# A change to a kernel

A Trainium2 kernel in raw Bass for eight cores. Each change is traced through the code before it is run; then its result is given, and at the end why.

## The inputs

From the reference program:

~~~python
kernel_name = 'mk_xattn_ffn_d2_seqx_r4_23f0f0'
~~~

The reference program's inputs, by name, type and shape, before any split over the cores:

~~~text
x: float32 [2, 1024, 256]
ctx_1024: float32 [2, 64, 256]
L0_xattn_Wq: float32 [256, 512]
L0_xattn_Wk: float32 [256, 512]
L0_xattn_Wv: float32 [256, 512]
L0_xattn_Wo: float32 [512, 256]
L0_xattn_bo: float32 [256]
L0_ffn_W1: float32 [8, 1024, 256]
L0_ffn_b1: float32 [8, 1024]
L0_ffn_W2: float32 [8, 256, 1024]
L0_ffn_b2: float32 [8, 256]
L1_xattn_Wq: float32 [256, 256]
L1_xattn_Wk: float32 [256, 256]
L1_xattn_Wv: float32 [256, 256]
L1_xattn_Wo: float32 [256, 256]
L1_ffn_gamma_x: float32 [256]
L1_ffn_gamma_slot: float32 [256]
L1_ffn_slot_embeds: float32 [8, 128, 256]
L1_ffn_w1: float32 [256, 1024]
L1_ffn_w2: float32 [1024, 256]
~~~

## The kernel

This version passes the check below. Parts that the changes do not touch are left out, as marked.

~~~python
import numpy as np
import concourse.bass as bass
from concourse import mybir
from contextlib import ExitStack
F32 = mybir.dt.float32
F32R = mybir.dt.float32r
ALU = mybir.AluOpType
ACT = mybir.ActivationFunctionType
AXX = mybir.AxisListType.X
CORES = 8
P = 128
BATCH, TOKENS, D = 2, 1024, 256
TILES = TOKENS // P
GROUPS = CORES // BATCH
GT = TOKENS // GROUPS
KT = D // P
KEYS = 64
H0, DH0 = 8, 64
WK = KEYS // GROUPS
H1, DH1 = 16, 16
PAIRS = H1 // 2
PC = 2 * DH1
INTER = 1024
OC = INTER // P
SLOTS = 1024
SM = SLOTS // P
CS = 2 * P
# ... lines 28 to 72 stand in the diff
PAIR_USERS = [(s[0][0], s[1]) for s in STEPS if s[0] == "T" or s[0] == "L" and s[1] != 3 or s[0] == "L_part" and s[2] == 0]
PAIR_OF = {u: ((n + 1) % 3) for n, u in enumerate(PAIR_USERS)}
PAIR_BEFORE = {u: PAIR_USERS[n - 3] if n >= 3 else None for n, u in enumerate(PAIR_USERS)}
PAIR_BANK = (2, 4, 6)
assert [PAIR_OF[u] for u in (("L", 0), ("L", 1), ("L", 2), ("L", 7), ("T", 6), ("T", 7))] == [1, 2, 0, 1, 2, 0]
PACK = {"ident": P, "ctx": KT * P, "pe": KT * KEYS, "mask_k": P, "mask_v": PC, "gx": KT, "gs": KT, "b1": GROUPS * OC}
def build(nc, x, packed, wq0T, wk0, wv0, wo0, bo, fw, fb2, wkv1T, wqo1T, slot, w1, w2, out):
    es = ExitStack()
    with es:
        base = 1152
        KB = 1024
        def place(name, cols, kb, dt=F32):
            return nc.alloc_sbuf_tensor_at(name, [P, cols], dt, offset=base + int(kb * KB))
        def sem(name):
            return es.enter_context(nc.semaphore(name))
# ... lines 88 to 102 left out
        vw_f = place("vw_f", GROUPS * D, 73)
# ... lines 104 to 107 left out
        z0 = place("z0", GROUPS * D, 133)
        z = [place(f"z{i}", D, 199 + i) for i in range(2)]
        z_hi = [place(f"z_hi{i}", D, 201 + i, F32R) for i in range(2)]
        z_lo = [place(f"z_lo{i}", D, 203 + i, F32R) for i in range(2)]
        probs = place("probs", 2 * P, 209)
        pT_hi = place("pT_hi", 2 * P, 210, F32R)
        pT_lo = place("pT_lo", 2 * P, 211, F32R)
# ... lines 115 to 122 stand in the diff
        q_lo = [place(f"q_lo{i}", KT * GT, kb, F32R) for i, kb in enumerate((193, 173))]
        o_hi = place("o_hi", KT * GT, 195, F32R)
        o_lo = place("o_lo", KT * GT, 197, F32R)
        lnx, xT_hi, xT_lo = {}, {}, {}
# ... lines 127 to 131 left out
        wk0s = place("wk0s", KT * 512, 29)
        wv0s = place("wv0s", KT * 512, 33)
        wq0s = place("wq0s", 4 * D, 37)
        wo0s = place("wo0s", 4 * D, 41)
# ... lines 136 to 146 stand in the diff
        slot_s = place("slot_s", SM * D, 183)
        own_l = place("own_l", SM * GT, 214)
        top = place("top", GT, 163)
        diag = place("diag", GT, 164)
# ... lines 151 to 171 left out
        at = 0
# ... lines 173 to 177 left out
        at = 0
# ... lines 179 to 185 left out
        psum = es.enter_context(nc.psum_tensor("psum", [P, 8 * 512], F32))
        bank = [psum[:, i * 512:(i + 1) * 512] for i in range(8)]
# ... lines 188 to 190 left out
        def pair(u):
            b = 0 if u == ("L", 3) else PAIR_BANK[PAIR_OF[u]]
            return psum[:, b * 512:(b + 2) * 512]
        in_pack, in_k0, in_v0, in_q0, in_o0, in_bo, in_b2, in_kv1, in_qo, in_slot = (
# ... lines 195 to 207 stand in the diff
        xT_psum, xT_hid, xT_lod = sem("xT_psum"), sem("xT_hi_done"), sem("xT_lo_done")
        bn_done, st_ready, fl_done, ve_ready, rs_ready, ln_ready = {}, {}, sem("fl_done"), {}, {}, {}
        for ch in "ABCD":
            bn_done[ch] = sem(f"bn_done{ch}")
            st_ready[ch] = sem(f"st_ready{ch}")
            ve_ready[ch] = sem(f"ve_ready{ch}")
            rs_ready[ch] = sem(f"rs_ready{ch}")
            ln_ready[ch] = sem(f"ln_ready{ch}")
        x_ready = {"B": sem("x1_ready"), "C": sem("x2_ready"), "D": sem("x3_ready")}
        xn_hid, xn_lod = sem("xn_hi_done"), sem("xn_lo_done")
        (sc_psum, mx_done, e_in, e_out, sm_done, rc_done, p_ready, pT_psum, pT_hid, pT_lod, a_out, w_used, c_hid, c_lod, z_prod, z_step,
         z_hid, z_lod, b_out) = (sem(n) for n in (
             "sc_psum", "mx_done", "e_in", "e_out", "sm_done", "rc_done", "p_ready", "pT_psum", "pT_hi_done", "pT_lo_done", "a_out",
             "w_used", "c_hi_done", "c_lo_done", "z_prod", "z_step", "z_hi_done", "z_lo_done", "b_out"))
        (q_psum, q_hid, q_lod, s_psum, s_sig, o_part, o_hid, o_lod, c_out) = (sem(n) for n in (
             "q_psum", "q_hi_done", "q_lo_done", "s_psum", "s_sig", "o_part", "o_hi_done", "o_lo_done", "c_out"))
        (l_own, top_done, top_psum, top_neg, diag_done, spread_psum, own_shift, own_exp, sum_step, sum_psum) = (sem(n) for n in (
# ... lines 225 to 228 left out
        (h_psum, g_act, g_hi, g_lo, p_part, pr_hid, pr_lod, e2_hid, e2_lod, y_psum, y_rec, y_ready) = (sem(n) for n in (
# ... lines 230 to 233 left out
        def f(ap):
            return ap.bitcast(F32)
        def split3(outp, lhs, rhs, start, stop):
            nc.tensor.matmul(outp, lhs[0], rhs[1], start=start, stop=False, skip_group_check=True)
            nc.tensor.matmul(outp, lhs[1], rhs[0], start=False, stop=False, skip_group_check=True)
            return nc.tensor.matmul(outp, lhs[0], rhs[0], start=False, stop=stop, skip_group_check=True)
        def both(hi, lo, start, n):
            return hi[:, start:start + n], lo[:, start:start + n]
        def xT_dst(ch, g):
            tiles = (xTD_hi, xTD_lo) if ch == "D" else (xT_hi[ch], xT_lo[ch])
            s = slice(g * GT, (g + 1) * GT) if ch == "D" else slice(0, GT)
# ... lines 245 to 254 stand in the diff
            was = PAIR_BEFORE[u]
            if was is None:
                return
            if was[0] == "L":
# ... lines 259 to 263 left out
        def _(sp):
            def load_w(g, k):
                part = slice(k * 4 * D, (k + 1) * 4 * D)
                if g >= 2:
                    sp.wait_ge(w_used, 4 * (g - 2) + k + 1)
                    sp.wait_ge(z_prod, 4 * (g - 2) + k + 1)
                sp.dma_start(w12r[g % 2][:, part], fw[g, k]).then_inc(in_w[g % 2][k], 16)
            def load_x(g):
                sp.dma_start(xg(g), x[g]).then_inc(in_x[g], 16)
            def load_pack():
                sp.dma_start(pack[:, :], packed).then_inc(in_pack, 16)
            def load_q0():
                sp.dma_start(wq0s[:, :], wq0T).then_inc(in_q0, 16)
            def load_b2():
                sp.wait_ge(consts, 3)
                sp.dma_start(z0[0:1, :], fb2).then_inc(in_b2, 16)
            def load_kv1():
                sp.dma_start(wkv1s[:, :], wkv1T).then_inc(in_kv1, 16)
            def load_qo():
# ... lines 283 to 315 stand in the diff
            sp.wait_ge(c_out, GROUPS)
            sp.dma_start(w1_f[:, :], w1).then_inc(in_ew1, 16)
            ov = out.rearrange("(t p) d -> t p d", p=P)
            for u in range(2):
                sp.wait_ge(y_ready, u + 1)
                sp.dma_start(ov[u, :, :], y[u][:, :]).then_inc(out_done, 16)
            sp.wait_ge(out_done, 32)
        @block.gpsimd
        def _(pool):
            g_ = nc.gpsimd
            g_.memset(ones[:, :], 1.0).then_inc(consts, 1)
            g_.memset(vB[:, :], 0.0).then_inc(consts, 1)
            g_.memset(z0[:, :], 0.0).then_inc(consts, 1)
            g_.memset(sc["mhalf"], -0.5).then_inc(consts, 1)
            pool.wait_ge(consts, 4)
            def bias(g, k):
# ... lines 332 to 339 left out
            def bias_sum(g, i):
# ... lines 341 to 353 left out
            def rstd(ch, g):
# ... lines 355 to 359 left out
            def zsplit(g):
                pool.wait_ge(z_hid, g + 1)
                g_.tensor_tensor(z_lo[g % 2][:, :], z[g % 2][:, :], f(z_hi[g % 2][:, :]), ALU.subtract).then_inc(z_lod, 1)
            def se_scale():
# ... lines 364 to 366 left out
                g_.tensor_tensor(sc["rss"], sc["ss"], sc["mhalf"], ALU.pow).then_inc(slot_rs, 1)
                pool.wait_ge(slot_rs, 2)
                g_.tensor_scalar(sc["rss"], sc["rss"], float(D) ** 0.5, None, ALU.mult).then_inc(slot_rs, 1)
                pool.wait_ge(slot_rs, 3)
                for i in range(2):
                    rows = slot_s[:, i * (4 * D):(i + 1) * (4 * D)].rearrange("p (m n) -> p m n", m=4)
                    g_.tensor_tensor(rows, rows, sc["rss"][:, 4 * i:4 * i + 4].unsqueeze(2).to_broadcast([P, 4, D]), ALU.mult).then_inc(slot_ready, 1)
            def normed(ch, g):
                pool.wait_ge(xn_hid, g + 1)
                part = slice(g * 2 * D, (g + 1) * 2 * D)
                g_.tensor_tensor(xn_lo[:, part], lnx["D"][:, :], f(xn_hi[:, part]), ALU.subtract).then_inc(xn_lod, 1)
            def heads_v():
                pool.wait_ge(vw_hid, 1)
                g_.tensor_tensor(vw_lo[:, :], vw_f[:, :], f(vw_hi[:, :]), ALU.subtract).then_inc(vw_lod, 1)
            def wqo():
                pool.wait_ge(wqo_hid, 1)
                g_.tensor_tensor(wqo_lo[:, :], wqo_f[:, :], f(wqo_hi[:, :]), ALU.subtract).then_inc(wqo_lod, 1)
# ... lines 384 to 393 stand in the diff
                pool.wait_ge(sum_step, 1)
# ... lines 395 to 401 stand in the diff
        @block.scalar
        def _(act):
            a_ = nc.scalar
            for dst, src, there in ((wk0s, wk0, in_k0), (wv0s, wv0, in_v0), (wo0s, wo0, in_o0)):
                act.dma_start(dst[:, :], src).then_inc(there, 16)
            act.dma_start(bo_s[:, :], bo.to_broadcast([P, D])).then_inc(in_bo, 16)
            def copy(dst, src, done):
                a_.activation(dst, src, ACT.Copy).then_inc(done, 1)
            xT_used = {"A": sc_psum, "B": b_out, "C": q_psum}
            def xT(ch, g):
# ... lines 412 to 415 left out
            def keys():
# ... lines 417 to 420 left out
            def heads_k():
# ... lines 422 to 426 left out
            def heads_v():
                act.wait_ge(vwf_done, 2)
                copy(vw_hi[:, :], vw_f[:, :], vw_hid)
            def softmax(g):
                act.wait_ge(e_in, g + 1)
                a_.activation(probs[:, :], probs[:, :], ACT.Exp, scale=DH0 ** -0.5).then_inc(e_out, 1)
            def probsT(g):
# ... lines 434 to 437 left out
            def l1_keys():
                act.wait_ge(kc_made, 1)
                copy(kc_hi[:, :], kc_f[:, :], kc_hid)
            def wqo():
                act.wait_ge(in_qo, 16)
                copy(wqo_hi[:, :], wqo_f[:, :], wqo_hid)
            def csplit(g):
# ... lines 445 to 447 left out
                copy(c_hi[g % 2][:, :], bank[5], c_hid)
            def zsplit(g):
# ... lines 450 to 452 left out
                copy(z_hi[g % 2][:, :], z[g % 2][:, :], z_hid)
            def squares(i):
                act.wait_ge(in_slot, 16)
                for m in range(4 * i, 4 * i + 4):
                    last = a_.activation(sq[:, m * D:(m + 1) * D], slot_s[:, m * D:(m + 1) * D], ACT.Square, accum_out=sc["ss"][:, m:m + 1])
                last.then_inc(slot_sq, 1)
            def se(q):
# ... lines 460 to 476 stand in the diff
                act.wait_ge(s_psum, n + 1)
                if g >= 1:
                    act.wait_ge(o_part, 2 * g - 1 + j // 2)
                a_.activation(sig[j][:, :], bank[6 + j % 2], ACT.Sigmoid, scale=DH1 ** -0.5).then_inc(s_sig, 1)
            def val(g, ct):
                act.wait_ge(o_part, 2 * g + 2)
                copy(o_hi[:, :], bank[3], o_hid)
            def normed(ch, g):
                act.wait_ge(ln_ready["D"], 2 * g + 2)
                copy(xn_hi[:, g * 2 * D:(g + 1) * 2 * D], lnx["D"][:, :], xn_hid)
            def logits(m):
# ... lines 488 to 490 left out
                a_.activation(ef[m % 3][:, :], pair(("L", m)), ACT.Exp, bias=sc["ncol"][:, m:m + 1],
                              accum_out=sc["zcol"][:, m:m + 1]).then_inc(l_exp, 1)
                copy(own_l[:, m * GT:(m + 1) * GT], pair(("L", m))[:, 0:GT], l_own)
                act.wait_ge(l_rec, m + 1)
                a_.activation(ef[m % 3][:, :], ef[m % 3][:, :], ACT.Copy, scale=sc["rcol"][:, m:m + 1]).then_inc(l_norm, 1)
            def weights_T(m):
# ... lines 497 to 507 left out
            def w2_(i):
                act.wait_ge(in_ew2, 16)
                copy(quarters(w2_hi, i), quarters(w2_f, i), w2_hid)
            def hidden(c, j):
# ... lines 512 to 516 left out
            def expert(c, j):
                if j == 3:
                    act.wait_ge(p_part, 4 * c + 4)
                    copy(quarters(pr_hi, c), bank[0], pr_hid)
            def spread(i):
                act.wait_ge(own_shift, i + 1)
                half = own_l[:, i * 4 * GT:(i + 1) * 4 * GT]
                a_.activation(half, half, ACT.Exp).then_inc(own_exp, 1)
            def own_split(i):
                act.wait_ge(own_exp, i + 1)
                half = slice(i * 4 * GT, (i + 1) * 4 * GT)
# ... lines 528 to 534 stand in the diff
                    steps[name](*which)
                if (name, *which) == ("softmax", GROUPS - 1):
                    a_.activation(sc["warm"][:, 0:1], ones[:, 0:1], ACT.Sigmoid).then_inc(warmed, 1)
                if (name, *which) == ("S_out", 2):
                    a_.activation(sc["warm"][:, 1:2], ones[:, 0:1], ACT.Gelu).then_inc(warmed, 1)
        @block.vector
        def _(dve):
            v_ = nc.vector
            def low(dst, src, hi, done):
                v_.tensor_tensor(dst, src, f(hi), ALU.subtract).then_inc(done, 1)
            def stats(ch, g):
# ... lines 546 to 553 left out
            def aggr(ch, g):
# ... lines 555 to 566 left out
            def normed(ch, g):
# ... lines 568 to 576 left out
            def xT(ch, g):
# ... lines 578 to 582 left out
            def keys():
# ... lines 584 to 586 left out
            def values():
                dve.wait_ge(consts, 2)
                dve.wait_ge(v0_psum, 1)
                for par in range(2):
                    rows = slice(DH0 * par, DH0 * (par + 1))
                    v_.tensor_copy(vB[rows, :].rearrange("p (n r j) -> p n r j", r=2, j=WK)[:, :, par, :],
                                   bank[1][rows, 0:4 * KEYS].rearrange("p (n j) -> p n j", j=WK)).then_inc(vB_done, 1)
            def heads_k():
# ... lines 595 to 602 left out
            def heads_v():
# ... lines 604 to 611 left out
            def scores_max(g):
# ... lines 613 to 616 left out
            def scores(g):
# ... lines 618 to 621 left out
            def softmax_sum(g):
# ... lines 623 to 626 left out
            def softmax_rec(g):
# ... lines 628 to 631 left out
            def softmax(g):
                dve.wait_ge(rc_done, g + 1)
                v_.tensor_tensor(pv, pv, wide(sc["rc"]), ALU.mult).then_inc(p_ready, 1)
            def probsT(g):
                dve.wait_ge(pT_hid, g + 1)
                low(pT_lo[:, :], bank[3][:, 0:2 * P], pT_hi[:, :], pT_lod)
            def attend(g):
                dve.wait_ge(a_out, g + 1)
                residual("B", g, 6)
            def l1_keys():
                dve.wait_ge(l1_psum, 1)
                v_.tensor_tensor(kc_f[:, :].rearrange("p (c h s) -> p c h s", c=KT, h=2),
                                 bank[7][:, 0:KT * KEYS].rearrange("p (c s) -> p c s", c=KT).unsqueeze(2).to_broadcast([P, KT, 2, KEYS]),
                                 packs["mask_k"].rearrange("p (h s) -> p h s", h=2).unsqueeze(1).to_broadcast([P, KT, 2, KEYS]),
                                 ALU.mult).then_inc(kc_made, 1)
                dve.wait_ge(kc_hid, 1)
                low(kc_lo[:, :], kc_f[:, :], kc_hi[:, :], kc_lod)
            def l1_values():
                dve.wait_ge(l1_psum, 2)
                v_.tensor_tensor(vc[:, :].rearrange("p (m n) -> p m n", n=PC), bank[7][:, 0:D].rearrange("p (m n) -> p m n", n=PC),
                                 packs["mask_v"].unsqueeze(1).to_broadcast([P, PAIRS, PC]), ALU.mult).then_inc(vc_made, 1)
            def csplit(g):
                dve.wait_ge(c_hid, g + 1)
                low(c_lo[g % 2][:, :], bank[5], c_hi[g % 2][:, :], c_lod)
            def ffn(g):
                dve.wait_ge(b_out, g + 1)
                residual("C", g, 4)
            def se_scale():
                v_.tensor_tensor(sc["gg"], packs["gx"], packs["gs"], ALU.mult).then_inc(gg_ready, 1)
            def se(q):
# ... lines 662 to 671 stand in the diff
            def val(g, ct):
                dve.wait_ge(o_hid, g + 1)
                low(o_lo[:, :], bank[3], o_hi[:, :], o_lod)
            def proj(g):
                dve.wait_ge(c_out, g + 1)
                residual("D", g, 3)
            def logits(m):
                dve.wait_ge(l_psum, m + 1)
                v_.tensor_reduce(sc["ncol"][:, m:m + 1], pair(("L", m)), AXX, ALU.max, negate=True).then_inc(l_max, 1)
                dve.wait_ge(l_exp, m + 1)
                v_.reciprocal(sc["rcol"][:, m:m + 1], sc["zcol"][:, m:m + 1]).then_inc(l_rec, 1)
            def weights_T(m):
# ... lines 684 to 693 left out
            def hidden(c, j):
# ... lines 695 to 701 left out
            def expert(c, j):
# ... lines 703 to 705 left out
            def own_top():
                dve.wait_ge(l_own, SM)
                v_.tensor_reduce(top[:, :], own_l[:, :].rearrange("p (m n) -> p n m", m=SM), AXX, ALU.max).then_inc(top_done, 1)
            def own_topT():
# ... lines 710 to 712 left out
                for u in range(2):
                    v_.tensor_scalar(diag[:, u * P:(u + 1) * P], ident, sc["nrow"][:, u:u + 1], None, ALU.mult).then_inc(diag_done, 1)
            def spread(i):
                dve.wait_ge(spread_psum, 1)
                half = own_l[:, i * 4 * GT:(i + 1) * 4 * GT].rearrange("p (m n) -> p m n", m=4)
                v_.tensor_tensor(half, half, bank[7][:, 0:GT].unsqueeze(1).to_broadcast([P, 4, GT]), ALU.add).then_inc(own_shift, 1)
            def own_split(i):
                dve.wait_ge(e2_hid, i + 1)
                half = slice(i * 4 * GT, (i + 1) * 4 * GT)
                low(e2T_lo[:, half], own_l[:, half], e2T_hi[:, half], e2_lod)
            def own_sumT():
                dve.wait_ge(sum_psum, 1)
                v_.reciprocal(sc["rrow"], bank[6][:, 0:2]).then_inc(y_rec, 1)
            def finish():
                dve.wait_ge(y_rec, 1)
                for u in range(2):
                    dve.wait_ge(y_psum, u + 1)
                    v_.scalar_tensor_tensor(out=y[u][:, :], in0=y_bank[u][:, 0:D], scalar=sc["rrow"][:, u:u + 1],
# ... lines 731 to 737 stand in the diff
                if name in steps:
                    steps[name](*which)
        @block.tensor
        def _(pe_):
            mm = nc.tensor.matmul
            def xT(ch, g):
# ... lines 744 to 747 left out
                elif n == 1:
# ... lines 749 to 765 left out
            def warm():
# ... lines 767 to 769 left out
            def keys():
# ... lines 771 to 773 left out
            def values():
                pe_.wait_ge(in_v0, 16)
                project_ctx(1, wv0s, v0_psum)
            def heads_k():
                pe_.wait_ge(in_q0, 16)
                pe_.wait_ge(kT0_done, 1)
                for k in range(KT):
                    for h in range(H0):
                        par, i = h % 2, h // 2
                        rows = slice(DH0 * par, DH0 * (par + 1))
# ... lines 784 to 786 left out
            def heads_v():
                pe_.wait_ge(vB_done, 2)
                pe_.wait_ge(in_o0, 16)
                for g in range(GROUPS):
                    if g == 2:
                        pe_.wait_ge(a_lod, 4)
                    for ct in range(4):
                        rows, b = slice(PC * ct, PC * (ct + 1)), (ct * GROUPS + g) * 2 * WK
# ... lines 795 to 798 left out
            def l1_keys():
                pe_.wait_ge(in_kv1, 16)
                pe_.wait_ge(vwf_done, 1)
                for ct in range(KT):
                    for k in range(KT):
                        last = mm(bank[7][:, ct * KEYS:(ct + 1) * KEYS], wkv1s[:, 2 * k * D + ct * P:2 * k * D + (ct + 1) * P], ctx_s[:, k * P:k * P + KEYS],
                                  start=k == 0, stop=k == KT - 1, skip_group_check=True)
                last.then_inc(l1_psum, 1)
            def l1_values():
                pe_.wait_ge(kc_made, 1)
                for k in range(KT):
                    last = mm(bank[7][:, 0:D], ctx_s[:, k * P:(k + 1) * P], wkv1s[:, (2 * k + 1) * D:(2 * k + 2) * D], start=k == 0, stop=k == KT - 1,
                              skip_group_check=True)
                last.then_inc(l1_psum, 1)
            def se(q):
# ... lines 814 to 823 left out
            def scores(g):
# ... lines 825 to 834 left out
            def probsT(g):
# ... lines 836 to 841 left out
            def attend(g):
# ... lines 843 to 850 left out
            def fuse(g, k):
# ... lines 852 to 854 left out
                for c in (2 * k, 2 * k + 1):
                    w1c, w2c = (4 * k + c % 2) * D, (4 * k + 2 + c % 2) * D
                    for m in range(KT):
                        last = mm(bank[5][:, m * D:(m + 1) * D], w12r[g % 2][:, w1c + m * P:w1c + (m + 1) * P],
                                  w12r[g % 2][:, w2c:w2c + D], start=c == 0 and m == 0, stop=c == OC - 1 and m == KT - 1,
                                  skip_group_check=True)
                last.then_inc(w_used, 1)
            def ffn(g):
# ... lines 863 to 869 left out
                for u in range(2):
# ... lines 871 to 874 left out
                    last = mm(o, ones_r[:, :], z_hi[g % 2][:, :], start=False, stop=True, skip_group_check=True)
                last.then_inc(b_out, 1)
            def query(g):
                pe_.wait_ge(xT_lod, XT_TURN["C", g] + 1)
                if g == 0:
                    pe_.wait_ge(wqo_lod, 1)
                    pe_.wait_ge(e_in, GROUPS)
                else:
                    pe_.wait_ge(q_lod, g)
                for ct in range(KT):
                    for k in range(KT):
                        last = split3(bank[2][:, ct * GT:(ct + 1) * GT], both(wqo_hi, wqo_lo, 2 * k * D + ct * P, P),
# ... lines 887 to 913 stand in the diff
                if ct == 0:
                    if g == 0:
                        pe_.wait_ge(vc_made, 1)
                        pe_.wait_ge(pT_lod, GROUPS)
                    else:
                        pe_.wait_ge(x_ready["D"], g)
                for i in range(4):
                    m = 4 * ct + i
                    last = mm(bank[3][PC * i:PC * (i + 1), ct * GT:(ct + 1) * GT], vc[:, m * PC:(m + 1) * PC],
                              sig[m // 2][:, m % 2 * GT:(m % 2 + 1) * GT], start=True, stop=True, skip_group_check=True)
                last.then_inc(o_part, 1)
            def proj(g):
                pe_.wait_ge(o_lod, g + 1)
                for u in range(2):
                    for ct in range(KT):
                        last = split3(bank[3][:, u * D:(u + 1) * D], both(o_hi, o_lo, ct * GT + u * P, P),
                                      both(wqo_hi, wqo_lo, (2 * ct + 1) * D, D), ct == 0, ct == KT - 1)
                last.then_inc(c_out, 1)
            def logits(m, start, n):
                for k in range(KT):
                    last = split3(pair(("L", m))[:, start:start + n], both(se_hi, se_lo, k * SLOTS + m * P, P),
                                  both(xTD_hi, xTD_lo, k * TOKENS + start, n), k == 0, k == KT - 1)
                return last
            def L_part(m, g):
# ... lines 938 to 940 left out
                if (m, g) == (0, 0):
                    pe_.wait_ge(x_ready["C"], GROUPS)
# ... lines 943 to 953 left out
            def L(m):
# ... lines 955 to 960 left out
            def weights_T(m):
# ... lines 962 to 964 left out
                    last = nc.tensor.transpose(pair(("T", m))[:, t * P:(t + 1) * P], ef[m % 3][:, t * P:(t + 1) * P], ident)
# ... lines 966 to 978 left out
            def hidden(c, j):
# ... lines 980 to 992 left out
            def expert(c, j):
# ... lines 994 to 1004 left out
            def own_topT():
# ... lines 1006 to 1010 left out
            def spread():
                pe_.wait_ge(diag_done, 2)
                mm(bank[7][:, 0:GT], ones[:, :], diag[:, :], start=True, stop=True, skip_group_check=True).then_inc(spread_psum, 1)
            def own_sumT():
# ... lines 1015 to 1018 left out
            def combine(c):
# ... lines 1020 to 1030 left out
            steps = {"warm": warm, "keys": keys, "values": values, "heads_k": heads_k, "heads_v": heads_v, "xT": xT, "l1_keys": l1_keys, "l1_values": l1_values, "se": se, "scores": scores, "probsT": probsT, "attend": attend,
# ... lines 1032 to 1043 left out
def kernel(**inputs):
# ... lines 1045 to 1066 left out
    for core in range(CORES):
# ... lines 1068 to 1087 left out
    outp = nc.dram_tensor("out_0", (GT, D), F32, kind="ExternalOutput").ap()
# ... lines 1089 to 1092 left out
~~~

## The check

Each version is built for the chip and then run in the instruction-level simulator with its race detector on. The run must end, and the outputs must be finite and agree with the reference within bounds. A version can fail by a data race, a semaphore race, a deadlock, NaN or inf, wrong values, a read of memory that it has not written, or a refusal by the build. The simulator fills memory that was never written with NaN and refuses most reads of bytes that still belong to an earlier tile.

## Change 1, to the kernel above

~~~diff
--- before.py
+++ after.py
@@ -28,45 +28,43 @@
 CHUNKS = SLOTS // CS
 LN_EPS, NORM_EPS = 1e-5, 1e-12
 WARM_UP = 12
-STACKED = 2
 WPARTS = 4
 ORDER = """
-warm stats.A.0 rstd.A.0 ld_x.0 ld_pack ld_q0 rstd.A.1 aggr.A.0 normed.A.0 keys_out keys xT_out.A.0 ld_x.1 stats.A.1 xT.A.0
-heads_k bias.0.0 rstd.A.2 bias.0.1 aggr.A.1 heads_k_out ld_w.0.0 ld_x.2 values ld_w.0.1 values_out heads_v_lo ld_x.3 ld_w.0.2
-scores.0 fuse.0.0 bias.0.2 scores_max.0 bias.0.3 scores_out.0 softmax.0 heads_v stats.A.2 bias_sum.0.0 normed.A.1 ld_w.0.3
-aggr.A.2 softmax_sum.0 softmax_rec.0 heads_v_out softmax_out.0 xT.A.1 normed.A.2 xT.A.2 xT_out.A.1 scores.1 bias_sum.0.1
-probsT.0 scores_max.1 scores_out.1 attend.0 ld_slot probsT_out.0 fuse.0.1 ld_b2 scores.2 softmax_sum.1 attend_out.0 stats.B.0
-softmax_rec.1 rstd.A.3 ld_kv1 ld_w.1.2 softmax.1 ld_w.1.0 xT_out.A.2 stats.A.3 aggr.B.0 aggr.A.3 squares.0 softmax_out.1
-probsT.1 fuse.0.2 xT.A.3 zsplit.0 scores_max.2 ld_w.1.1 scores_out.2 rstd.B.0 softmax_sum.2 ld_qo attend.1 ld_w.2.1 se_scale
-bias.1.0 softmax_rec.2 probsT_out.1 normed.A.3 ld_w.1.3 normed.B.0 attend_out.1 xT.B.0 fuse.0.3 scores.3 softmax.2 squares.1
-ld_w.2.2 ld_w.2.3 l1_keys xT_out.A.3 bias.1.1 ffn.0 probsT.2 l1_values softmax_out.2 fuse.1.0 fuse.1.1 se.0 ld_w.2.0
-scores_max.3 xT_out.B.0 csplit.0 l1_keys_out fuse.1.2 ffn_out.0 stats.C.0 bias.1.2 softmax.3 attend.2 fuse.1.3 aggr.C.0 se.1
-scores_out.3 l1_values_out stats.B.1 rstd.C.0 xT.B.1 rstd.B.1 bias.1.3 fuse.2.0 bias_sum.1.0 xT.C.0 fuse.2.1 fuse.2.2
-aggr.B.1 normed.C.0 fuse.2.3 ld_w.3.3 se_out.0 probsT_out.2 bias_sum.1.1 normed.B.1 csplit.1 bias.2.0 probsT.3 ffn.1
-softmax_sum.3 ld_w.3.0 bias.2.1 se.2 attend.3 fuse.3.0 attend_out.2 query.0 xT_out.B.1 fuse.3.1 xT.B.2 softmax_rec.3 fuse.3.2
-stats.B.2 softmax_out.3 aggr.B.2 wqo xT.C.1 zsplit.1 bias.2.2 se.3 ffn.2 rstd.B.2 probsT_out.3 se_out.1 bias.2.3 csplit.2
-ffn_out.1 attend_out.3 wqo_lo query.1 bias_sum.2.0 xT_out.C.0 rstd.C.1 ld_w.3.1 bias_sum.2.1 stats.C.1 ld_w.3.2 aggr.C.1
-normed.B.2 stats.B.3 sig.0.0 se_out.2 sig.0.1 aggr.B.3 xT_out.B.2 query_out.0 zsplit.2 fuse.3.3 bias.3.0 normed.C.1
-xT_out.C.1 sig.0.2 sig.0.3 val.0.0 se_out.3 bias.3.1 val.0.1 ffn_out.2 stats.C.2 aggr.C.2 query_out.1 bias.3.2 xT.B.3
-normed.C.2 xT.C.2 sig_out.0.0 rstd.B.3 sig.1.0 sig_out.0.1 sig_out.0.2 sig.1.1 normed.B.3 proj.0 csplit.3 val.1.0 query.2
-sig_out.0.3 sig.1.2 ffn.3 val_out.0.1 sig.1.3 xT_out.B.3 rstd.C.2 xT_out.C.2 proj_out.0 sig_out.1.0 stats.D.0 bias.3.3
-sig_out.1.1 spread_keys bias_sum.3.0 sig.2.0 bias_sum.3.1 zsplit.3 query_out.2 rstd.D.0 rstd.C.3 aggr.D.0 val.1.1 ffn_out.3
-sig_out.1.2 sig.2.1 sig.2.2 sig.2.3 xT.C.3 proj.1 query.3 sig_out.1.3 sig_out.2.0 stats.C.3 aggr.C.3 val.2.0 val_out.1.1
-normed.C.3 xT.D.0 normed.D.0 sig_out.2.1 val.2.1 sig_out.2.2 xT_out.C.3 sig.3.0 proj_out.1 sig.3.1 sig.3.2 stats.D.1
-normed_out.D.0 aggr.D.1 proj.2 sig_out.2.3 query_out.3 xT_out.D.0 val_out.2.1 normed.D.1 sig.3.3 val.3.0 val.3.1 xT.D.1
-sig_out.3.0 L_part.0.0 proj_out.2 proj.3 sig_out.3.1 stats.D.2 L_part.1.0 rstd.D.1 L_part.0.1 sig_out.3.2 L_part.2.0
-normed_out.D.1 xT.D.2 w2.0 sig_out.3.3 aggr.D.2 val_out.3.1 rstd.D.2 normed.D.2 xT_out.D.1 L_part.1.1 xT.D.3 L_part.0.2
-L_part.0.3 w2.1 proj_out.3 normed_out.D.2 rstd.D.3 stats.D.3 L_part.1.2 aggr.D.3 normed.D.3 L_part.2.1 L_part.2.2 L_part.1.3
-L_part.2.3 xT_out.D.2 xT_out.D.3 L_out.0 T.0 L_out.1 L_out.2 L.3 T_out.0 T.1 L.4 T_out.1 w2.2 normed_out.D.3 L_out.3 L_out.4
-L.5 L_out.5 T_out.2 T.2 T_out.3 S.0 T.3 w2.3 S_out.0 L_out.6 L.6 w1.0 T_out.4 T.4 T.5 S.1 L.7 S.2 T_out.5 hidden.0.0 w1.1
-hidden.0.1 T.6 hidden.0.2 w1.2 w1.3 hidden.0.3 L_out.7 own_top T.7 hidden.1.0 expert.0.0 hidden.1.1 own_topT expert.0.1
-expert.0.2 spread hidden.1.2 hidden_out.0.0 hidden_out.0.1 S_out.1 hidden_out.0.2 hidden.1.3 expert.0.3 S_out.2
-hidden_out.0.3 T_out.6 hidden.2.0 hidden_out.1.0 S.3 expert.1.0 expert.1.1 own_sumT own_topT_out combine.0 T_out.7
-hidden_out.1.1 hidden_out.1.2 expert.1.2 hidden.2.1 spread_out.0 hidden.2.2 spread_out.1 expert.1.3 expert_out.0.3
-own_split.0 hidden.2.3 S_out.3 hidden.3.0 own_split.1 hidden_out.1.3 hidden_out.2.0 hidden_out.2.1 expert_out.1.3
-hidden_out.2.2 expert.2.0 expert.2.1 expert.2.2 hidden_out.2.3 hidden_out.3.0 hidden_out.3.1 expert_out.2.3 combine.1
-hidden.3.1 hidden_out.3.2 expert.2.3 hidden.3.2 hidden_out.3.3 expert_out.3.3 own_sumT_out finish hidden.3.3 expert.3.0
-expert.3.1 expert.3.2 expert.3.3 own_sum combine.2 combine.3
+ld_pack ld_q0 ld_x.0 ld_w.0.0 ld_x.1 ld_w.0.1 ld_w.0.2 ld_w.0.3 ld_x.2 ld_x.3 ld_b2 ld_kv1 ld_w.1.0 ld_w.1.1 ld_w.1.2 ld_w.1.3
+ld_qo ld_slot warm keys keys_out stats.A.0 aggr.A.0 rstd.A.0 values normed.A.0 fuse.0.0 ld_w.2.0 heads_k values_out stats.A.1
+aggr.A.1 heads_k_out bias.0.0 fuse.0.1 ld_w.2.1 xT.A.0 xT_out.A.0 rstd.A.1 heads_v normed.A.1 scores.0 heads_v_out
+scores_max.0 bias.0.1 fuse.0.2 ld_w.2.2 bias.0.2 scores_out.0 bias.0.3 bias_sum.0.0 bias_sum.0.1 stats.A.2 xT.A.1 fuse.0.3
+ld_w.2.3 aggr.A.2 stats.A.3 softmax.0 softmax_sum.0 xT_out.A.1 softmax_rec.0 heads_v_lo rstd.A.2 zsplit.0 l1_keys
+softmax_out.0 probsT.0 csplit.0 scores.1 probsT_out.0 wqo attend.0 fuse.1.0 ld_w.3.0 normed.A.2 scores_max.1 scores_out.1
+fuse.1.1 ld_w.3.1 attend_out.0 softmax.1 xT.A.2 aggr.A.3 bias.1.0 bias.1.1 bias.1.2 bias.1.3 stats.B.0 aggr.B.0 squares.0
+softmax_sum.1 l1_keys_out softmax_rec.1 softmax_out.1 xT_out.A.2 fuse.1.2 ld_w.3.2 squares.1 probsT.1 scores.2 rstd.A.3
+rstd.B.0 normed.B.0 probsT_out.1 xT.B.0 scores_max.2 scores_out.2 softmax.2 normed.A.3 softmax_sum.2 attend.1 fuse.1.3
+ld_w.3.3 xT_out.B.0 attend_out.1 stats.B.1 wqo_lo se_scale xT.A.3 softmax_rec.2 xT_out.A.3 ffn.0 aggr.B.1 bias_sum.1.0
+rstd.B.1 l1_values ffn_out.0 scores.3 csplit.1 softmax_out.2 stats.C.0 probsT.2 l1_values_out probsT_out.2 fuse.2.0
+scores_max.3 se.0 aggr.C.0 scores_out.3 softmax.3 normed.B.1 attend.2 rstd.C.0 normed.C.0 softmax_sum.3 xT.C.0 softmax_rec.3
+attend_out.2 xT_out.C.0 softmax_out.3 se_out.0 bias_sum.1.1 bias.2.0 xT.B.1 query.0 probsT.3 zsplit.1 xT_out.B.1 se.1 bias.2.1
+se_out.1 stats.B.2 bias.2.2 ffn.1 ffn_out.1 se.2 query_out.0 bias.2.3 bias_sum.2.0 stats.C.1 probsT_out.3 fuse.2.1 fuse.2.2
+aggr.C.1 rstd.C.1 aggr.B.2 rstd.B.2 fuse.2.3 se_out.2 normed.C.1 xT.C.1 normed.B.2 bias_sum.2.1 attend.3 xT_out.C.1 se.3
+attend_out.3 xT.B.2 query.1 csplit.2 se_out.3 bias.3.0 xT_out.B.2 sig.0.0 fuse.3.0 stats.B.3 zsplit.2 ffn.2 sig_out.0.0
+query_out.1 ffn_out.2 aggr.B.3 stats.C.2 aggr.C.2 bias.3.1 sig.0.1 bias.3.2 bias.3.3 fuse.3.1 sig_out.0.1 sig.0.2 sig_out.0.2
+fuse.3.2 sig.0.3 sig_out.0.3 val.0.0 rstd.C.2 normed.C.2 rstd.B.3 xT.C.2 sig.1.0 normed.B.3 xT_out.C.2 val.0.1 bias_sum.3.0
+fuse.3.3 xT.B.3 sig_out.1.0 val_out.0.1 xT_out.B.3 proj.0 proj_out.0 sig.1.1 csplit.3 bias_sum.3.1 query.2 stats.D.0 zsplit.3
+sig_out.1.1 sig.1.2 ffn.3 sig_out.1.2 sig.1.3 aggr.D.0 query_out.2 val.1.0 sig_out.1.3 sig.2.0 rstd.D.0 ffn_out.3 sig_out.2.0
+sig.2.1 stats.C.3 aggr.C.3 rstd.C.3 normed.D.0 val.1.1 normed.C.3 sig_out.2.1 normed_out.D.0 val_out.1.1 sig.2.2 sig_out.2.2
+sig.2.3 sig_out.2.3 xT.C.3 xT.D.0 xT_out.C.3 proj.1 query.3 proj_out.1 val.2.0 w2.0 xT_out.D.0 stats.D.1 w2.1 query_out.3
+aggr.D.1 val.2.1 val_out.2.1 rstd.D.1 w2.2 normed.D.1 sig.3.0 sig_out.3.0 sig.3.1 normed_out.D.1 sig_out.3.1 proj.2 sig.3.2
+sig_out.3.2 sig.3.3 proj_out.2 sig_out.3.3 stats.D.2 aggr.D.2 rstd.D.2 val.3.0 val.3.1 xT.D.1 val_out.3.1 xT_out.D.1
+normed.D.2 normed_out.D.2 proj.3 xT.D.2 L_part.0.0 proj_out.3 stats.D.3 L_part.1.0 aggr.D.3 L_part.0.1 rstd.D.3 xT_out.D.2
+L_part.2.0 normed.D.3 normed_out.D.3 xT.D.3 L_part.1.1 xT_out.D.3 L_part.0.2 L_part.0.3 L_part.1.2 L_part.2.1 L_part.2.2
+L_part.1.3 L_out.0 L_part.2.3 T.0 L_out.1 L_out.2 L.3 T_out.0 T.1 T_out.1 L_out.3 L.4 L_out.4 L.5 T.2 L_out.5 S.0 T_out.2 T.3
+T_out.3 w1.0 w1.1 S_out.0 L.6 T.4 L_out.6 T_out.4 w1.2 w1.3 S.1 T.5 T_out.5 L.7 S_out.1 L_out.7 T.6 own_top T_out.6 S.2
+hidden.0.0 hidden_out.0.0 own_topT T.7 T_out.7 hidden.0.1 hidden_out.0.1 hidden.0.2 hidden_out.0.2 hidden.0.3 own_topT_out
+S_out.2 S.3 spread w2.3 expert.0.0 expert.0.1 hidden_out.0.3 hidden.1.0 spread_out.0 spread_out.1 hidden_out.1.0 hidden.1.1
+expert.0.2 expert.0.3 hidden_out.1.1 expert_out.0.3 own_sum hidden.1.2 hidden_out.1.2 hidden.1.3 hidden_out.1.3 expert.1.0
+expert.1.1 expert.1.2 expert.1.3 hidden.2.0 expert_out.1.3 S_out.3 hidden_out.2.0 hidden.2.1 hidden_out.2.1 hidden.2.2
+hidden_out.2.2 hidden.2.3 own_split.0 hidden_out.2.3 expert.2.0 expert.2.1 hidden.3.0 hidden_out.3.0 expert.2.2 expert.2.3
+own_split.1 hidden.3.1 hidden_out.3.1 own_sumT expert_out.2.3 hidden.3.2 hidden_out.3.2 hidden.3.3 expert.3.0 own_sumT_out
+expert.3.1 expert.3.2 hidden_out.3.3 expert.3.3 combine.0 expert_out.3.3 combine.1 combine.2 combine.3 finish
 """
 STEPS = [tuple(int(part) if part.isdigit() else part for part in word.split(".")) for word in ORDER.split()]
 XT_TURN = {s[1:]: n for n, s in enumerate(s for s in STEPS if s[0] == "xT")}
@@ -115,8 +113,6 @@
         wqo_hi = place("wqo_hi", 2 * KT * D, 109, F32R)
         wqo_lo = place("wqo_lo", 2 * KT * D, 113, F32R)
         wqo_f = place("wqo_f", 2 * KT * D, 113)
-        kw = place("kw", PAIRS * P, 141, F32R)
-        q_stack = [place(f"q_stack{i}", PAIRS * GT, 145 + 8 * i, F32R) for i in range(2)]
         vc = place("vc", PAIRS * PC, 161)
         sig = [place(f"sig{i}", 2 * GT, 163 + 2 * i) for i in range(4)]
         q_hi = [place(f"q_hi{i}", KT * GT, kb, F32R) for i, kb in enumerate((191, 171))]
@@ -136,11 +132,9 @@
         wkv1s = place("wkv1s", KT * 2 * D, 45)
         kT0 = place("kT0", 4 * KEYS, 49)
         vB = place("vB", 2 * 4 * KEYS, 50)
-        kc_hi = place("kc_hi", KT * P, 137, F32R)
-        kc_lo = place("kc_lo", KT * P, 138, F32R)
-        kc_f = place("kc_f", KT * P, 138)
-        kz_hi = place("kz_hi", PAIRS * P, 179, F32R)
-        kz_lo = place("kz_lo", PAIRS * P, 175, F32R)
+        kc_hi = place("kc_hi", KT * P, 141, F32R)
+        kc_lo = place("kc_lo", KT * P, 142, F32R)
+        kc_f = place("kc_f", KT * P, 142)
         hcT = place("hcT", KT * KEYS, 139)
         bo_s = place("bo_s", D, 140)
         sq = place("sq", SM * D, 153)
@@ -195,13 +189,12 @@
             sem(n) for n in ("in_pack", "in_k0", "in_v0", "in_q0", "in_o0", "in_bo", "in_b2", "in_kv1", "in_qo", "in_slot"))
         in_x = [sem(f"in_x{i}") for i in range(GROUPS)]
         in_w = [[sem(f"in_w{i}_{k}") for k in range(WPARTS)] for i in range(2)]
-        q_in = [[sem(f"q_in{i}_{k}") for k in range(2)] for i in range(2)]
-        kw_in, in_ew1, in_ew2, out_done = (sem(n) for n in ("kw_in", "in_ew1", "in_ew2", "out_done"))
+        in_ew1, in_ew2, out_done = (sem(n) for n in ("in_ew1", "in_ew2", "out_done"))
         (consts, ones_done, hc_ready, k0_psum, v0_psum, kT0_done, vB_done, bo_done, a_psum, a_hid, a_lod, vw_psum, vwf_done,
-         vw_hid, vw_lod, l1_psum, kc_made, kc_hid, kc_lod, kz_zero, kz_done, vc_made, wqo_hid, wqo_lod) = (sem(n) for n in (
+         vw_hid, vw_lod, l1_psum, kc_made, kc_hid, kc_lod, vc_made, wqo_hid, wqo_lod) = (sem(n) for n in (
              "consts", "ones_done", "hc_ready", "k0_psum", "v0_psum", "kT0_done", "vB_done", "bo_done", "a_psum", "a_hi_done",
              "a_lo_done", "vw_psum", "vwf_done", "vw_hi_done", "vw_lo_done", "l1_psum", "kc_made", "kc_hi_done",
-             "kc_lo_done", "kz_zero", "kz_done", "vc_made", "wqo_hi_done", "wqo_lo_done"))
+             "kc_lo_done", "vc_made", "wqo_hi_done", "wqo_lo_done"))
         slot_sq, slot_rs, slot_ready, gg_ready, se_psum, se_hid, se_lod = (sem(n) for n in (
             "slot_sq", "slot_rs", "slot_ready", "gg_ready", "se_psum", "se_hi_done", "se_lo_done"))
         w1_hid, w1_lod, w2_hid, w2_lod, warmed = (sem(n) for n in ("w1_hi_done", "w1_lo_done", "w2_hi_done", "w2_lo_done", "warmed"))
@@ -245,10 +238,6 @@
             return [t[:, :].rearrange("p (k n) -> p k n", k=KT)[:, :, s] for t in tiles]
         def xT_bank(ch, g):
             return bank[XT_TURN[ch, g] % 2]
-        def kc_rows(t, i):
-            return t[PC * i:PC * (i + 1), :].rearrange("p (c n) -> p c n", c=KT)
-        def kz_rows(t, i):
-            return t[PC * i:PC * (i + 1), :].rearrange("p (c i n) -> p c i n", c=KT, i=4)[:, :, i, :]
         def quarters(t, q):
             return t[:, q * 512:(q + 1) * 512]
         def wait_pair(eng, u):
@@ -283,33 +272,12 @@
                 sp.dma_start(wqo_f[:, :], wqo1T).then_inc(in_qo, 16)
             def load_slot():
                 sp.dma_start(slot_s[:, :], slot).then_inc(in_slot, 16)
-            def l1_keys():
-                sp.wait_ge(kc_hid, 1)
-                sp.wait_ge(kc_lod, 1)
-                for i in range(4):
-                    for s, src in enumerate((kc_hi, kc_hi, kc_lo)):
-                        sp.dma_start(f(kw[PC * s:PC * (s + 1), :]).rearrange("p (c i n) -> p c i n", c=KT, i=4)[:, :, i, :],
-                                     f(src[PC * i:PC * (i + 1), :]).rearrange("p (c n) -> p c n", c=KT)).then_inc(kw_in, 16)
-            def query(g):
-                if g >= STACKED:
-                    return
-                sp.wait_ge(q_lod, g + 1)
-                if g == 1:
-                    sp.wait_ge(slot_sq, 2)
-                if g >= 2:
-                    sp.wait_ge(s_psum, 4 * (g - 1))
-                for i in range(4):
-                    for s, src in enumerate((q_lo[g % 2], q_hi[g % 2], q_hi[g % 2])):
-                        sp.dma_start(f(q_stack[g % 2][PC * s:PC * (s + 1), :]).rearrange("p (c i n) -> p c i n", c=KT, i=4)[:, :, i, :],
-                                     f(src[PC * i:PC * (i + 1), :]).rearrange("p (c n) -> p c n", c=KT)).then_inc(q_in[g % 2][i // 2], 16)
-            steps = {"ld_pack": load_pack, "ld_q0": load_q0, "ld_x": load_x, "ld_w": load_w, "ld_b2": load_b2, "ld_kv1": load_kv1, "ld_qo": load_qo, "ld_slot": load_slot,
-                     "l1_keys_out": l1_keys, "query_out": query}
+            steps = {"ld_pack": load_pack, "ld_q0": load_q0, "ld_x": load_x, "ld_w": load_w, "ld_b2": load_b2, "ld_kv1": load_kv1, "ld_qo": load_qo, "ld_slot": load_slot}
             for name, *which in STEPS:
                 if name in steps:
                     steps[name](*which)
             sp.wait_ge(se_lod, 4)
-            sp.wait_ge(kz_done, 8)
-            sp.wait_ge(kw_in, 12 * 16)
+            sp.wait_ge(l1_psum, 2)
             sp.wait_ge(z_step, 4 * GROUPS)
             sp.wait_ge(b_out, GROUPS)
             sp.dma_start(w2_f[:, :], w2).then_inc(in_ew2, 16)
@@ -384,10 +352,6 @@
             def w2_(i):
                 pool.wait_ge(w2_hid, i + 1)
                 g_.tensor_tensor(quarters(w2_lo, i), quarters(w2_f, i), f(quarters(w2_hi, i)), ALU.subtract).then_inc(w2_lod, 1)
-            def spread_keys():
-                pool.wait_ge(sc_psum, GROUPS)
-                for t in (kz_hi, kz_lo):
-                    g_.memset(f(t[:, :]), 0.0).then_inc(kz_zero, 1)
             def own_sum():
                 pool.wait_ge(own_exp, 2)
                 g_.tensor_tensor(part_sum[:, :], own_l[:, 0:4 * GT], own_l[:, 4 * GT:8 * GT], ALU.add).then_inc(sum_step, 1)
@@ -395,7 +359,7 @@
                 g_.tensor_tensor(part_sum[:, 0:2 * GT], part_sum[:, 0:2 * GT], part_sum[:, 2 * GT:4 * GT], ALU.add).then_inc(sum_step, 1)
                 pool.wait_ge(sum_step, 2)
                 g_.tensor_tensor(part_sum[:, 0:GT], part_sum[:, 0:GT], part_sum[:, GT:2 * GT], ALU.add).then_inc(sum_step, 1)
-            steps = {"heads_v_lo": heads_v, "wqo_lo": wqo, "spread_keys": spread_keys, "own_sum": own_sum, "bias": bias, "bias_sum": bias_sum, "rstd": rstd, "zsplit": zsplit, "se_scale": se_scale, "normed_out": normed, "w2": w2_}
+            steps = {"heads_v_lo": heads_v, "wqo_lo": wqo, "own_sum": own_sum, "bias": bias, "bias_sum": bias_sum, "rstd": rstd, "zsplit": zsplit, "se_scale": se_scale, "normed_out": normed, "w2": w2_}
             for name, *which in STEPS:
                 if name in steps:
                     steps[name](*which)
@@ -460,17 +424,10 @@
                 act.wait_ge(gg_ready, 1)
                 act.wait_ge(se_psum, q + 1)
                 a_.activation(quarters(se_hi, q), bank[7], ACT.Copy, scale=sc["gg"][:, q // 2:q // 2 + 1]).then_inc(se_hid, 1)
-            def spread_keys():
-                act.wait_ge(kz_zero, 2)
-                for i in range(4):
-                    copy(kz_rows(kz_hi, i), kc_rows(kc_hi, i), kz_done)
             def query(g):
                 act.wait_ge(q_psum, g + 1)
-                if g >= 2 + STACKED:
+                if g >= 2:
                     act.wait_ge(s_psum, 4 * (g - 1))
-                elif g >= 2:
-                    for half in range(2):
-                        act.wait_ge(q_in[g % 2][half], 6 * 16 * (g // 2))
                 copy(q_hi[g % 2][:, :], bank[2], q_hid)
             def sig_(g, j):
                 n = 4 * g + j
@@ -528,7 +485,7 @@
                 copy(e2T_hi[:, half], own_l[:, half], e2_hid)
             steps = {"keys_out": keys, "heads_k_out": heads_k, "heads_v_out": heads_v, "squares": squares,
                      "xT_out": xT, "softmax": softmax, "probsT_out": probsT, "l1_keys_out": l1_keys, "wqo": wqo, "csplit": csplit, "zsplit": zsplit,
-                     "se_out": se, "spread_keys": spread_keys, "query_out": query, "sig_out": sig_, "val_out": val, "normed_out": normed, "L_out": logits,
+                     "se_out": se, "query_out": query, "sig_out": sig_, "val_out": val, "normed_out": normed, "L_out": logits,
                      "T_out": weights_T, "S_out": slots, "w1": w1_, "w2": w2_, "hidden_out": hidden, "expert_out": expert, "spread_out": spread, "own_split": own_split}
             for name, *which in STEPS:
                 if name in steps:
@@ -662,10 +619,6 @@
                 dve.wait_ge(se_hid, q + 1)
                 v_.scalar_tensor_tensor(out=quarters(se_lo, q), in0=bank[7], scalar=sc["gg"][:, q // 2:q // 2 + 1],
                                         in1=f(quarters(se_hi, q)), op0=ALU.mult, op1=ALU.subtract).then_inc(se_lod, 1)
-            def spread_keys():
-                dve.wait_ge(kz_zero, 2)
-                for i in range(4):
-                    v_.tensor_copy(kz_rows(kz_lo, i), kc_rows(kc_lo, i)).then_inc(kz_done, 1)
             def query(g):
                 dve.wait_ge(q_hid, g + 1)
                 low(q_lo[g % 2][:, :], bank[2], q_hi[g % 2][:, :], q_lod)
@@ -731,7 +684,7 @@
                                             in1=xs[:, u * D:(u + 1) * D], op0=ALU.mult, op1=ALU.add).then_inc(y_ready, 1)
             steps = {"keys": keys, "values_out": values, "heads_k_out": heads_k, "heads_v_out": heads_v, "stats": stats, "aggr": aggr, "normed": normed, "xT_out": xT, "scores_max": scores_max, "scores_out": scores, "softmax_sum": softmax_sum, "softmax_rec": softmax_rec, "softmax_out": softmax, "probsT_out": probsT, "attend_out": attend,
                      "l1_keys_out": l1_keys, "l1_values_out": l1_values, "csplit": csplit, "ffn_out": ffn, "se_scale": se_scale, "se_out": se,
-                     "spread_keys": spread_keys, "query_out": query, "val_out": val, "proj_out": proj, "L_out": logits, "T_out": weights_T,
+                     "query_out": query, "val_out": val, "proj_out": proj, "L_out": logits, "T_out": weights_T,
                      "S_out": slots, "w1": w1_, "hidden_out": hidden, "expert_out": expert, "own_top": own_top, "own_topT_out": own_topT, "spread_out": spread, "own_split": own_split,
                      "own_sumT_out": own_sumT, "finish": finish}
             for name, *which in STEPS:
@@ -887,27 +840,22 @@
                                       tokens("C", k), k == 0, k == KT - 1)
                 last.then_inc(q_psum, 1)
             def sig_(g, j):
-                n = 4 * g + j
-                if g >= STACKED:
-                    pe_.wait_ge(q_lod, g + 1)
-                    pe_.wait_ge(kz_done, 8)
-                elif j < 2:
-                    pe_.wait_ge(q_in[g % 2][j], 6 * 16 * (g // 2 + 1))
-                if n == 0:
-                    pe_.wait_ge(kw_in, 12 * 16)
+                turn = 4 * g + j
+                pe_.wait_ge(q_lod, g + 1)
+                if turn == 0:
+                    pe_.wait_ge(kc_lod, 1)
                     pe_.wait_ge(x_ready["B"], GROUPS)
-                elif n == 1:
+                elif turn == 1:
                     pe_.wait_ge(se_lod, 4)
                 else:
-                    pe_.wait_ge(s_sig, n - 1)
-                for i in range(2):
-                    m = 2 * j + i
-                    if g >= STACKED:
-                        last = split3(bank[6 + j % 2][:, i * GT:(i + 1) * GT], both(kz_hi, kz_lo, m * P, P),
-                                      both(q_hi[g % 2], q_lo[g % 2], m // 4 * GT, GT), True, True)
-                        continue
-                    last = mm(bank[6 + j % 2][:, i * GT:(i + 1) * GT], kw[0:3 * PC, m * P:(m + 1) * P],
-                              q_stack[g % 2][0:3 * PC, m * GT:(m + 1) * GT], start=True, stop=True, skip_group_check=True)
+                    pe_.wait_ge(s_sig, turn - 1)
+                for n, (keys, q) in enumerate(((kc_hi, q_lo), (kc_lo, q_hi), (kc_hi, q_hi))):
+                    for i in range(2):
+                        m = 2 * j + i
+                        rows = slice(PC * (m % 4), PC * (m % 4 + 1))
+                        last = mm(bank[6 + j % 2][:, i * GT:(i + 1) * GT], keys[rows, m // 4 * P:(m // 4 + 1) * P],
+                                  q[g % 2][rows, m // 4 * GT:(m // 4 + 1) * GT], start=n == 0,
+                                  stop=n == 2, skip_group_check=True)
                 last.then_inc(s_psum, 1)
             def val(g, ct):
                 pe_.wait_ge(s_sig, 4 * g + 2 * ct + 2)
~~~

### Trace

1. The hunks in order.
   - `STACKED` is removed and `ORDER` rewritten. The same list drives all five queues, `XT_TURN` and `PAIR_USERS`.
   - `kw` and `q_stack` are removed.
   - `kc_hi` moves from 137 to 141, and `kc_lo`/`kc_f` from 138 to 142. `kz_hi` and `kz_lo` are removed.
   - Semaphores `q_in`, `kw_in`, `kz_zero` and `kz_done` are removed, along with the helpers `kc_rows` and `kz_rows`.
   - SP loses the DMA steps `l1_keys_out` and `query_out`. Its `w2` load now waits `l1_psum` 2 instead of `kz_done` and `kw_in`.
   - Pool, Activation and Vector lose `spread_keys`.
   - Activation `query` waits only `s_psum` for g >= 2.
   - PE `sig_` reads `kc_*` and `q_*` in 32-row slices, three terms per head pair, into bank 6 or 7.

2. `ORDER` and the pair assertion. The new users run L0, L1, L2, T0, T1, L4, L5, T2, T3, L6, T4, T5, L7, T6, T7; L.3 is excluded. With `(n + 1) % 3`, L0=1, L1=2, L2=0, L7 (n=12) =1, T6 (13) =2, T7 (14) =0. This matches the assertion `[1, 2, 0, 1, 2, 0]`.

3. Does any printed wait point forward in the new list?
   - `sig.0.0` waits `x_ready["B"]` 4; `attend_out.3` stands before it. It also waits `kc_lod` 1 (`l1_keys_out`) and `q_lod` 1 (`query_out.0`), both earlier.
   - `sig.0.1` waits `se_lod` 4; `se_out.3` stands earlier.
   - `query.0` waits `e_in` 4, met by `scores_out.3`, which is earlier.
   - `val.0.0` waits `pT_lod` 4, from `probsT_out.3`, earlier.
   - `ld_b2` waits `consts` 3, from memsets at the head of Pool.
   - `ld_w.2.0` needs `w_used` 1 and `z_prod` 1. The first comes from `fuse.0.0`; the `bias` body is left out. Behind it SP has only later weight loads, so nothing earlier is starved.

   The `xT` bodies are partly left out. No cycle shows in printed lines.

4. New `kc` addresses. Each tile is `[128, 256]` F32, 1 KiB: `kc_hi` at 141 to 142, `kc_lo` and `kc_f` at 142 to 143. `bo_s` occupies 140 to 141 and the removed `kw` held 141 to 145, so the named neighbours are clear. `kc_f` shares bytes with `kc_lo`: `kc_hi` is copied from `kc_f`, `kc_hid` is awaited, and then `low(kc_lo, kc_f, kc_hi)` subtracts in place, element onto the same element. That ordering is intact.

5. The `w2` load drops the waits that protected the old `kc` tiles. Does it now overwrite keys still in use? The `w2_f` placement is left out. The waits now there are `se_lod` 4, `l1_psum` 2 (raised by the matmuls on `wkv1s`/`ctx`), `z_step` (for `z0`) and `b_out`. The later `w1` load waits `c_out` 4, which follows every `sig`. Nothing printed puts `w2_f` on 141 to 143, so this stays open without counting as a fault.

6. Reuse of `q_hi[g % 2]`. For g=2, Activation waits `s_psum` 4, which `sig.0.3` brings; for g=3 it waits 8, from `sig.1.3`. PE `s_psum` rises once per `sig`, on its last matmul, and the Trainium skill's tensor-engine page has matmuls complete in program order. `q_lo` follows through `q_hid`. The DMA readers of `q_hi`/`q_lo` are gone with `q_in`, so their waits are not missed.

7. Reuse of score banks. `sig` turn 2 waits `s_sig` 1, so bank 6 has been read after turn 0. Turn 15 waits `s_sig` 14, so turn 13's bank 7 has been read. Turn 1 takes bank 7 after `se_lod` 4. PE against Activation is therefore guarded.

8. Now the matmuls inside one `sig`. Take g=0, j=0: bank 6. For `i=0`, m=0, `rows` = 0:32 and columns 0:256. For `i=1`, m=1, `rows` = 32:64 and columns 256:512. Both outputs cover all 128 partitions, because `keys[rows, m // 4 * P:(m // 4 + 1) * P]` has 128 columns. The issue order is:
   - n=0,i=0 (row tile 0)
   - n=0,i=1 (row tile 32)
   - n=1,i=0 (row tile 0)
   - n=1,i=1 (row tile 32)
   - n=2,i=0 (row tile 0)
   - n=2,i=1 (row tile 32)

   For j=1 the rows are 64:96 and 96:128 in bank 7; j=7//4 never arises, since m runs to 7 and m=4 returns to rows 0:32. Operand starts 0/32/64/96 are legal and both operands of each matmul share them.

9. Are consecutive row tiles kept apart? Queue order is all that stands between them; there is no semaphore between i=0 and i=1. The tensor-engine page says matmuls of distinct row groups run concurrently in the array, starting about 4 ns apart. The PSUM page of the Trainium skill says two TensorE writes from different row tiles into one bank at the same time are a collision, left to software; it measures error 1004 from four fp32 columns per matmul up. Here each writes 256 columns, in the same bank and the same four quadrants. Disjoint columns do not help, because the collision goes by bank and quadrant.

10. Did the removed form have this? The stacked path used `kw[0:3 * PC, ...]`, 96 rows from partition 0 for every m. The `kz` path used all 128 rows, zero padded. Both always start at row 0, so successive matmuls never sat in different row tiles. The change introduces the hazard, in the very first `sig` and in all 16.

11. Written bits as well. n=0,i=0 with `start=True` sets bits on columns 0:256. n=0,i=1 with `start=True` clears the whole bank's bits over those quadrants and sets only 256:512. n=1,i=0 (`start=False`) then finds its bits clear and overwrites, so `kc_hi*q_lo` is lost for even m. n=2 adds normally. i=1 keeps all three terms. `fuse` guards against exactly this with a single start per bank. The lost term is only the low-part correction of q, so the output error may or may not pass the bounds; the value is finite.

12. Weighing. The row-tile collision occurs in `sig.0.0` on every schedule and comes before any output comparison. The lost correction term is certain too, but its size is uncertain and it shows only at the end. No cycle or unwritten read was found. The forecast is a PSUM bank conflict between unordered writes of two row tiles, with wrong values as the second possibility.

Verdict before the run: it fails with a data race (chance of passing: 13 in 100).

### Result

The version failed with a data race.

~~~text
PsumBankConflict: PSUM bank conflict (core 0): PE WRITE(psum) and the earlier PE WRITE(psum) both use PSUM bank 6, partitions 0-31, and nothing orders them: the earlier instruction is PE instruction #303 and engine PE is only synchronized with PE instructions through #282. PSUM collision: two Tensor Engine matmuls from different row tiles (stationary operands at SBUF partitions 0 and 32, tiling mode 32x128) write the same PSUM bank quadrant (partitions 0-127 and 0-127) without ordering. The PE array runs different row tiles of one tiling mode concurrently; on trn2 this is NRT error 1004 (PSUM_COLLISION) at 4 or more fp32 columns per matmul and silently wrong sums at 1-2 columns.
Prior Instruction I-1693 :  PE Matmult wait:S[x1_ready]>=4 out=[dt.float32@psum_set+3072:[[4096, 128], [1, 256]]] in=[dt.float32r@q_lo0_92_set:[[512, 32], [1, 256]], dt.float32r@kc_hi_113_set:[[256, 32], [1, 128]]] start_tensor_calc=True stop_tensor_calc=False tile_size=(32, 128) tile_position=(0, 0) 
Current Instruction I-1694 :  PE Matmult out=[dt.float32@psum_set+3328:[[4096, 128], [1, 256]]] in=[dt.float32r@q_lo0_92_set+16384:[[512, 32], [1, 256]], dt.float32r@kc_hi_113_set+8192:[[256, 32], [1, 128]]] start_tensor_calc=True stop_tensor_calc=False tile_size=(32, 128) tile_position=(32, 0) 
~~~

## Trying a fix

Steps 8 to 10 found this fault: I-1693 and I-1694 are `sig.0.0`'s n=0 matmuls for i=0 and i=1. The repair tried here finishes one row tile before the other starts, by a completion count. Grouping the three terms per head pair makes one wait enough and also cures step 11.

~~~diff
--- before.py
+++ after.py
@@ -190,5 +190,5 @@
         in_x = [sem(f"in_x{i}") for i in range(GROUPS)]
         in_w = [[sem(f"in_w{i}_{k}") for k in range(WPARTS)] for i in range(2)]
-        in_ew1, in_ew2, out_done = (sem(n) for n in ("in_ew1", "in_ew2", "out_done"))
+        in_ew1, in_ew2, out_done, s_half = (sem(n) for n in ("in_ew1", "in_ew2", "out_done", "s_half"))
         (consts, ones_done, hc_ready, k0_psum, v0_psum, kT0_done, vB_done, bo_done, a_psum, a_hid, a_lod, vw_psum, vwf_done,
          vw_hid, vw_lod, l1_psum, kc_made, kc_hid, kc_lod, vc_made, wqo_hid, wqo_lod) = (sem(n) for n in (
@@ -850,8 +850,11 @@
                 else:
                     pe_.wait_ge(s_sig, turn - 1)
-                for n, (keys, q) in enumerate(((kc_hi, q_lo), (kc_lo, q_hi), (kc_hi, q_hi))):
-                    for i in range(2):
-                        m = 2 * j + i
-                        rows = slice(PC * (m % 4), PC * (m % 4 + 1))
+                for i in range(2):
+                    m = 2 * j + i
+                    rows = slice(PC * (m % 4), PC * (m % 4 + 1))
+                    if i == 1:
+                        last.then_inc(s_half, 1)
+                        pe_.wait_ge(s_half, turn + 1)
+                    for n, (keys, q) in enumerate(((kc_hi, q_lo), (kc_lo, q_hi), (kc_hi, q_hi))):
                         last = mm(bank[6 + j % 2][:, i * GT:(i + 1) * GT], keys[rows, m // 4 * P:(m // 4 + 1) * P],
                                   q[g % 2][rows, m // 4 * GT:(m // 4 + 1) * GT], start=n == 0,
~~~

The last i=0 matmul raises `s_half`, and i=1 waits for `turn + 1`, so the row tiles are ordered in all 16 turns. The second `start=True` clears bits only after the first sum is complete. Turns 2 and later stay behind `s_sig`. One semaphore is added where seven were removed. The remaining risk is the left-out tenants of 141 to 143 and a second fault in the rewritten `ORDER`; both look less likely than a pass. Chance of passing: 84 in 100.

The patched version passed the check.

The pass bears out that the two row tiles of one `sig` (0 and 32, or 64 and 96) needed an order, and it shows that the rewritten `ORDER` and addresses 141 to 143 hold in the check; the patched version was not run on a chip. The patch cures the fault. It gives up the overlap of a step's two row tiles in all 16 steps. No run tested the regrouped loops alone, so the cure of step 11's lost term is not proven separately.

## Why change 1 failed

The rule that decides the case is on the Trainium skill's PSUM page: matmuls of different row tiles may not write one bank and quadrant at the same time, and software has to keep them apart. Before the change, the stationary operand in `sig_` always started at partition 0. After it, I-1693 and I-1694 take theirs from partitions 0 and 32, and both write bank 6 in all four quadrants with no wait between them.

A chip would be harmed: the page measures error 1004 from 4 fp32 columns per matmul, and these write 256.

The trace in hindsight. The forecast was right, and steps 8 to 10 decided it.

Step 1, "waits only `s_psum`", is false: `query` on Activation also keeps `act.wait_ge(q_psum, g + 1)`.

Step 3, "Behind it SP has only later weight loads", is false: SP also stores both halves of `out`, after the `w2` and `w1` loads.

Step 8, "j=7//4 never arises", is false: the index that uses `// 4` is m, and m // 4 reaches 1 from m=4.

Step 11's second fault is real by the skill page's written-bits rule, but no run showed it: the check stopped first. The patched version lacks it, because the three terms of i=0 are complete before the `start=True` of i=1.

Step 3's claim about `scores_out.3` and step 5 on `w2_f` rested on left-out lines. The failing run reached `sig.0.0`, which stands behind `query.0` on PE, so the `e_in` wait was met. The patched version then ran to its end with no race, so the check found no overwrite of the keys by the `w2` load.

To carry over. When zero-padded full-height matmuls become 32-row slices, check that matmuls of one tiling mode whose operands start in different row tiles never write one PSUM bank quadrant unless a wait or an explicit drain puts the later one after the earlier one's completion, and that a second `start` does not clear the bits of a group still open in that bank quadrant.
